# A change to a kernel

A Trainium2 kernel in raw Bass. Each change is traced through the code before it is run; then its result is given, and at the end why.

## The inputs

From the reference program:

~~~python
kernel_name = 'mk_xattn_ffn_d1_seqx_r8_09ea27'
~~~

The reference program's inputs, by name, type and shape:

~~~text
x: float32 [16, 64, 256]
ctx_2048: float32 [16, 64, 256]
L0_xattn_w: float32 [256]
L0_xattn_u: float32 [256]
L0_ffn_gate_w: float32 [256, 32]
L0_ffn_w_gate: float32 [32, 256, 96]
L0_ffn_w_up: float32 [32, 256, 96]
L0_ffn_w_down: float32 [32, 96, 256]
~~~

## The kernel

This version passes the check below. Parts that the changes do not touch are left out, as marked.

~~~python
from contextlib import ExitStack
import concourse.bass as bass
from concourse import mybir
F32 = mybir.dt.float32
F32R = mybir.dt.float32r
BF16 = mybir.dt.bfloat16
ALU = mybir.AluOpType
ACT = mybir.ActivationFunctionType
AX = mybir.AxisListType
P = 128
TOP = 8
EPS = 1e-5
LIMIT = 60.0
SEED = 2.0 ** -56
class Chain:
    def __init__(self, engine, sem):
        self.engine, self.sem, self.count, self.turn = engine, sem, 0, None
    def add(self, instruction):
        self.count += 1
        instruction.then_inc(self.sem, 1)
        return self.count if self.turn is None else self.turn * self.per_turn + self.count
    def wait(self, value):
        self.engine.wait_ge(self.sem, value)
    def link(self, instruction):
        self.wait(self.add(instruction))
    def enter(self, turn, per_turn):
        self.turn, self.per_turn, self.entered = turn, per_turn, self.count
    def leave(self, turns):
        assert self.count - self.entered == self.per_turn, (self.count - self.entered, self.per_turn)
        self.count += (turns - 1) * self.per_turn
        self.turn = None
class Unit:
    def __init__(self, n, tile, tiles, slot, norms, capped):
        self.n, self.tile, self.tiles, self.slot = n, tile, tiles, slot
        self.first_norm, self.second_norm = norms or (None, None)
        self.capped = capped
def program(nc, x, ctx_in, decay, bonus, gate_w, w_gate, w_up, w_down, out):
    NB, S, C = x.shape
    E, _, INTER = w_gate.shape
    T = NB * S
    TILES = T // P
    HALF = T // 2
    HT = TILES // 2
    KT = C // P
    BPT = P // S
    NT = 2
    SP1 = S + 1
    CAP = 2 * (T * TOP // E)
    FT = E * INTER // P
    EG = 4
    GT = EG * INTER // P
    GF = EG * INTER
    GROUPS = E // EG
    assert GT * P == GF and CAP >= HALF and KT == 2 and GROUPS % 2 == 0
    PART = KT * GF
# ... lines 56 to 62 left out
    with ExitStack() as stack:
        def sb(name, shape, dt=F32):
            return stack.enter_context(nc.sbuf_tensor(name, shape, dt))
        def sem(name):
            return stack.enter_context(nc.semaphore(name))
# ... lines 68 to 74 left out
        table_in, table_out = sb("table_in", [P, 1]), sb("table_out", [P, 1])
        neg_half = sb("neg_half", [P, HT])
        decay_sb = sb("decay_sb", [P, KT])
        bonus_sb = sb("bonus_sb", [P, KT])
# ... lines 79 to 85 left out
        gate_lo = sb("gate_lo", [P, KT, E], F32R)
        x_sb = sb("x_sb", [P, TILES, C])
        ctx_sb = sb("ctx_sb", [P, HT, C])
        ctx_tile = sb("ctx_tile", [P, 1, C])
        x1 = sb("x1", [P, TILES, C])
        h_hi = sb("h_hi", [P, KT, T], F32R)
        h_lo = sb("h_lo", [P, KT, T], F32R)
        route = sb("route", [3 * E, T], BF16)
        counts = sb("counts", [P, E])
        def sets(name, shape, dt=F32):
            return [sb(f"{name}{i}", shape(n), dt) for i, n in enumerate((NT, NT, 1))]
        PAIRS = BPT * KT
        stats, mv = sets("stats", lambda n: [P, n, 6]), sets("mv", lambda n: [P, n, 2])
        var, rstd = sets("var", lambda n: [P, n]), sets("rstd", lambda n: [P, n])
        normed = sets("normed", lambda n: [P, n, C])
        keys, values = (sets(name, lambda n: [P, n * PAIRS, SP1]) for name in ("keys", "values"))
        state = sets("state", lambda n: [P, 2, n * PAIRS, SP1])
        num, den = (sets(name, lambda n: [P, n * PAIRS, S]) for name in ("num", "den"))
        inv = [sb(f"inv{i}", [P, NT * PAIRS, S]) for i in range(2)]
        mixed = sets("mixed", lambda n: [P, KT * n * P])
        def route_sets(name, shape, dt=F32):
            return [sb(f"{name}{i}", shape(n), dt) for i, n in enumerate((HT, 1))]
        expd, replaced, rank, wts, rest = (
            route_sets(name, lambda n: [P, n, E]) for name in ("expd", "replaced", "rank", "wts", "rest"))
        top, neg_max = route_sets("top", lambda n: [P, n, TOP]), route_sets("neg_max", lambda n: [P, n])
        top_sum = route_sets("top_sum", lambda n: [P, 2, n])
        mask = route_sets("mask", lambda n: [P, n, E], BF16)
        parts = route_sets("parts", lambda n: [P, n, 3 * E], BF16)
        tile_hi = sb("tile_hi", [P, KT, P], F32R)
        tile_lo = sb("tile_lo", [P, KT, P], F32R)
# ... lines 116 to 124 left out
        bank = [stack.enter_context(nc.psum_tensor(f"bank{i}", [P, 512], F32)) for i in range(8)]
# ... lines 126 to 134 left out
        x_landed = [sem(f"x_landed{i}") for i in range(3)]
# ... lines 136 to 139 left out
        pool_chain, dve_chain, act_chain = sem("pool_chain"), sem("dve_chain"), sem("act_chain")
# ... lines 141 to 144 left out
        var_ready, rstd_ready = sem("var_ready"), sem("rstd_ready")
        k_normed, k_turned, v_turned = sem("k_normed"), sem("k_turned"), sem("v_turned")
        keys_ready, den_ready, inv_ready = sem("keys_ready"), sem("den_ready"), sem("inv_ready")
        mixed_ready, mixed_turned = sem("mixed_ready"), sem("mixed_turned")
        h_normed, h_turned, h_hi_ready, h_lo_ready = sem("h_normed"), sem("h_turned"), sem("h_hi_ready"), sem("h_lo_ready")
# ... lines 150 to 157 left out
        first_units = [Unit(n, NT * n, NT, n, (n, n + 3), False) for n in range(2)]
        LATER = HT
        def later(n):
            return Unit(n, n + 2, 1, 2, (n * 2, n * 2 + 1), True)
        early = Unit(2, HT, 1, 2, (2, 5), True)
        first_routed = Unit(0, 0, HT, 0, None, False)
        early_routed = Unit(1, HT, 1, 1, None, True)
        def later_routed(n):
            return Unit(n - 1, n + 2, 1, 1, None, True)
        ROUTED = 1 + LATER
        TURNS = GROUPS // 2
        STEPS = GROUPS * GT
        TURN_STEPS = 2 * GT
        def raw_parts(slot, part):
            r = raw[slot][:, part, :]
            if part < 2:
                return r.rearrange("p (e k i) -> p k e i", e=EG, k=KT)
            return r
        def split_view(w, slot, part):
            v = w[slot][:, part, :]
            if part < 2:
                return v.rearrange("p (k e i) -> p k e i", e=EG, k=KT)
            return v
        def up_weight(w, slot, part, k, j):
            at = k * GF + j * P
            return w[slot][:, part, at:at + P]
        def down_weight(w, slot, j, m):
            return w[slot][:, 2, j * C:(j + 1) * C].rearrange("p (c k) -> p k c", k=KT)[:, m, :]
        block = stack.enter_context(nc.Block())
        @block.sync
        def _(sp):
            sp.dma_start(x_sb[:, 0:1, :], xt[:, 0:1, :]).then_inc(x_landed[0], 16)
            sp.dma_start(x_sb[:, NT:2 * NT, :], xt[:, NT:2 * NT, :]).then_inc(x_landed[1], 16)
            sp.dma_start(ctx_sb[:, NT:2 * NT, :], ct[:, NT:2 * NT, :]).then_inc(ctx_landed[1], 16)
            sp.dma_start(x_sb[:, HT:, :], xt[:, HT:, :]).then_inc(x_landed[2], 16)
            def load(slot, group):
                experts = bass.ds(group * EG, EG)
                for part, w in ((0, wg_dram), (1, wu_dram)):
                    sp.dma_start(raw[slot][:, part, :].rearrange("p (e n) -> p e n", e=EG),
                                 w[:, experts, :]).then_inc(raw_landed[slot], 16)
                sp.dma_start(raw[slot][:, 2, :].rearrange("p (n c) -> p n c", n=GT),
                             wd_dram[:, bass.ds(group * GT, GT), :]).then_inc(raw_landed[slot], 16)
            sp.dma_start(ctx_tile[:], ct[:, HT:HT + 1, :]).then_inc(tile_landed, 16)
            load(0, 0)
            load(1, 1)
            def load_context(n):
                sp.wait_ge(v_turned, n)
                sp.dma_start(ctx_tile[:], ct[:, bass.ds(n + 2, 1), :]).then_inc(tile_landed, 16)
            def reload(half, slot, it, group):
                done = it * 6 + (half * GROUPS + slot + 1) * 3
                sp.wait_ge(w_hi_ready, done)
                sp.wait_ge(w_lo_ready, done)
                load(slot, group)
# ... lines 211 to 219 left out
            for quarter in range(4):
                sp.wait_ge(out_ready, quarter + 1)
                tiles = slice(quarter * NT, (quarter + 1) * NT)
                sp.dma_start(ot[:, tiles, :], x1[:, tiles, :]).then_inc(out_stored, 16)
            sp.wait_ge(out_stored, 64)
        @block.gpsimd
        def _(pool):
            pool.sem_inc(t_lo_ready, 1)
            chain = Chain(pool, pool_chain)
            pool.memset(ident[:], 0.0)
            pool.memset(ident_bf[:], 0.0)
            pool.memset(expert3[:], 0.0)
            pool.memset(zeros_bf[:], 0.0)
            pool.memset(ones_bf[:], 1.0)
            chain.link(pool.memset(earlier[:], 1.0))
            pool.affine_select(out=ident[:], in_=ident[:], compare_op=ALU.not_equal, fill=1.0, base=0,
                               pattern=[[-1, P]], channel_multiplier=1).then_inc(consts_ready, 1)
            pool.affine_select(out=ident_bf[:], in_=ident_bf[:], compare_op=ALU.not_equal, fill=1.0, base=0,
                               pattern=[[-1, P]], channel_multiplier=1)
            pool.affine_select(out=earlier[:], in_=earlier[:], compare_op=ALU.is_gt, fill=0.0, base=0,
                               pattern=[[1, P]], channel_multiplier=-1)
            for part in range(3):
                chain.link(pool.affine_select(out=expert3[:], in_=expert3[:], compare_op=ALU.not_equal, fill=1.0,
                                              base=-part * E, pattern=[[-1, E]], channel_multiplier=1))
            pool.memset(neg_half[:], -0.5).then_inc(consts_ready, 1)
            def split_low(slot, part, group):
                pool.wait_ge(w_hi_ready, group * 3 + part + 1)
                if not isinstance(group, int) or group >= 2:
                    pool.wait_ge(down_done, (group - 1) * GT + 2)
                pool.tensor_tensor(split_view(wlo, slot, part), raw_parts(slot, part),
                                   split_view(whi, slot, part).bitcast(F32), ALU.subtract).then_inc(w_lo_ready, 1)
            pool.wait_ge(consts_ready, 2)
            def power(u, norm):
                pool.wait_ge(var_ready, norm + 1)
                pool.tensor_tensor(rstd[u.slot][:], var[u.slot][:], neg_half[:, 0:u.tiles], ALU.pow).then_inc(rstd_ready, 1)
            def keep_low(u):
                pool.wait_ge(h_lo_ready, u.n + 1)
                pool.tensor_copy(h_lo[:, :, bass.ds(u.tile * P, P)], tile_lo[:].bitcast(F32)).then_inc(h_lo_kept, 1)
            for u in (*first_units, early):
                power(u, u.first_norm)
            for part in range(3):
                split_low(0, part, 0)
            for u in first_units:
                power(u, u.second_norm)
            power(early, early.second_norm)
            def product_low(n, k):
                pool.wait_ge(t_hi_ready, n + 2)
                pool.wait_ge(down_done, n + 1)
                pool.tensor_tensor(t_lo[k % 2][:], t_sb[:], t_hi[k % 2][:].bitcast(F32), ALU.subtract).then_inc(t_lo_ready, 1)
            def turn(half, it, front, back, final=False):
                for k in range(TURN_STEPS):
                    if not final or k < TURN_STEPS - 1:
                        product_low(it * TURN_STEPS + (half * STEPS + k), k)
                    if front and k == 0:
                        power(front, front.first_norm)
                    if front and k == 5:
                        power(front, front.second_norm)
                    ahead = k // GT + 1
                    if ahead == 1 or not final:
                        split_low(ahead % 2, k % GT, it * 2 + (half * GROUPS + ahead))
                    if back and k == 0:
                        keep_low(back)
            with pool.Fori(0, TURNS - 1) as it:
                turn(0, it, later(it + 3), later(it + 2))
            turn(0, TURNS - 1, None, later(TURNS + 1))
            with pool.Fori(0, TURNS - 1) as it:
                turn(1, it, None, None)
            turn(1, TURNS - 1, None, None, final=True)
        @block.scalar
        def _(act):
            act.dma_start(x_sb[:, 1:NT, :], xt[:, 1:NT, :]).then_inc(x_landed[0], 16)
            act.dma_start(decay_sb[:], decay.rearrange("(p k) -> p k", k=KT)).then_inc(small_landed, 16)
            act.dma_start(bonus_sb[:], bonus.rearrange("(p k) -> p k", k=KT)).then_inc(small_landed, 16)
            act.dma_start(ctx_sb[:, 0:NT, :], ct[:, 0:NT, :]).then_inc(ctx_landed[0], 16)
            act.dma_start(gate_sb[:], gate_w.rearrange("(p k) e -> p k e", k=KT)).then_inc(gate_landed, 16)
            act.sem_inc(t_hi_ready, 1)
            act.sem_inc(silu_fetched, 1)
            chain = Chain(act, act_chain)
            def decay_factors():
                act.wait_ge(small_landed, 32)
                act.wait_ge(zeroed, 1)
                for n, table in zip((NT, 1), factors):
                    for k in range(KT):
                        rows = table[:, k * n * BPT:(k + 1) * n * BPT, 1:]
                        nc.scalar.activation(rows, rows, ACT.Exp, bias=decay_sb[:, k:k + 1]).then_inc(factors_ready, 1)
                act.wait_ge(shift_ready, 1)
                nc.scalar.activation(gain[:], near[:], ACT.Exp).then_inc(factors_ready, 1)
            def exps(u):
                act.wait_ge(k_turned if u.slot < 2 else v_turned, u.n + 1)
                per, cols = u.tiles * BPT, u.tiles * P
                for k in range(KT):
                    fr = k_ps[u.slot][:, k * cols:(k + 1) * cols].rearrange("p (b s) -> p b s", s=S)
                    last = nc.scalar.activation(keys[u.slot][:, k * per:(k + 1) * per, 1:], fr, ACT.Exp,
                                                bias=shift[:, k:k + 1])
                last.then_inc(keys_ready, 1)
            def invert():
                for u in first_units:
                    act.wait_ge(den_ready, u.n + 1)
                    chain.link(nc.scalar.activation(inv[u.slot][:], den[u.slot][:], ACT.Ln))
                    nc.scalar.activation(inv[u.slot][:], inv[u.slot][:], ACT.Exp, scale=-1.0).then_inc(inv_ready, 1)
            def spread_experts():
                act.wait_ge(consts_ready, 2)
                nc.scalar.activation(spread[:], expert3[:, :, None].to_broadcast([3 * E, E, INTER]), ACT.Copy).then_inc(tables_ready, 1)
            def take_h(u):
                act.wait_ge(h_turned, u.n + 1)
                cols = u.tiles * P
                fr = h_ps[u.slot][:, 0:KT * cols].rearrange("p (k t) -> p k t", k=KT)
                if u.slot < 2:
                    at = u.tile * P
                    nc.scalar.activation(h_hi[:, :, at:at + cols], fr, ACT.Copy).then_inc(h_hi_ready, 1)
                else:
                    nc.scalar.activation(tile_hi[:], fr, ACT.Copy).then_inc(h_hi_ready, 1)
                    act.wait_ge(h_hi_ready, u.n + 1)
                    nc.scalar.activation(h_hi[:, :, bass.ds(u.tile * P, P)], tile_hi[:].bitcast(F32), ACT.Copy)
            def route_exps(u):
                act.wait_ge(max_ready, u.n + 1)
                for t in range(u.tiles):
                    last = nc.scalar.activation(expd[u.slot][:, t, :], logits_ps[u.slot][:, t * E:(t + 1) * E], ACT.Exp,
                                                bias=neg_max[u.slot][:, t:t + 1])
                last.then_inc(expd_ready, 1)
            def take_route(u):
                act.wait_ge(parts_turned, u.n + 1)
                cols = u.tiles * P
                fr = parts_ps[u.slot][0:3 * E, 0:cols]
                nc.scalar.activation(route[:, bass.ds(u.tile * P, cols)], fr, ACT.Copy).then_inc(route_ready, 1)
            def fetch_silu(n):
                act.wait_ge(silu_fetched, n + 1)
                nc.scalar.activation(table_out[:], table_in[:], ACT.Silu).then_inc(silu_fetched, 1)
            def split_high(slot, part, group):
                act.wait_ge(raw_landed[slot], group * 24 + (48 - slot * 24))
                if not isinstance(group, int) or group >= 2:
                    act.wait_ge(down_done, (group - 1) * GT + 2)
                nc.scalar.activation(split_view(whi, slot, part), raw_parts(slot, part), ACT.Copy).then_inc(w_hi_ready, 1)
            nc.scalar.preload_act_table_set("natural_log_exp_and_others")
            decay_factors()
            for u in first_units:
                exps(u)
            act.wait_ge(gate_landed, 16)
            nc.scalar.activation(gate_hi[:], gate_sb[:], ACT.Copy).then_inc(gate_hi_ready, 1)
            for part in range(3):
                split_high(0, part, 0)
            exps(early)
            invert()
            spread_experts()
            for u in first_units:
                take_h(u)
            route_exps(first_routed)
            def step(n, k, between=None):
                act.wait_ge(g_ready, n + 1)
                act.wait_ge(t1_ready, n + 1)
                nc.scalar.activation(s_sb[:], g_ps[k % 2][:], ACT.Silu).then_inc(s_ready, 1)
                if between:
                    between()
                act.wait_ge(t_ready, n + 2)
                act.wait_ge(down_done, n + 1)
                nc.scalar.activation(t_hi[k % 2][:], t_sb[:], ACT.Copy).then_inc(t_hi_ready, 1)
            def turn(half, it, front, back, routed, first_turn=False, final=False):
                def all_exps():
                    if back:
                        route_exps(routed)
                    if front:
                        exps(front)
                    fetch_silu(it * 2)
                beside = {2: all_exps}
                if first_turn:
                    beside[0] = lambda: take_route(first_routed)
                    beside[1] = lambda: take_h(back)
                if half == 0 and not first_turn:
                    fetch_silu(it * 2 - 1)
                for k in range(TURN_STEPS):
                    step(it * TURN_STEPS + (half * STEPS + k), k, beside.get(k) if half == 0 else None)
                    if back and k == 0 and not first_turn:
                        take_h(back)
                    ahead = k // GT + 1
                    if ahead == 1 or not final:
                        split_high(ahead % 2, k % GT, it * 2 + (half * GROUPS + ahead))
                    if back and k == TURN_STEPS - 1:
                        take_route(routed)
            def take_y(half):
                act.wait_ge(down_done, (half + 1) * STEPS + 2)
                if half:
                    act.wait_ge(y_turned, 2)
                for q in range(2):
                    cols = slice(q * NT * P, (q + 1) * NT * P)
                    nc.scalar.activation(y_sb[:, 0, cols], y_ps[0][:, cols], ACT.Copy).then_inc(y_copied[0], 1)
            turn(0, 0, later(3), later(2), later_routed(2), first_turn=True)
            with act.Fori(1, TURNS - 1) as it:
                turn(0, it, later(it + 3), later(it + 2), later_routed(it + 2))
            turn(0, TURNS - 1, None, later(TURNS + 1), later_routed(TURNS + 1))
            take_y(0)
            with act.Fori(0, TURNS - 1) as it:
                turn(1, it, None, None, None)
            turn(1, TURNS - 1, None, None, None, final=True)
            take_y(1)
        @block.tensor
        def _(pe):
            def turn_kv(u):
                if u is first_units[0]:
                    pe.wait_ge(consts_ready, 1)
                pe.wait_ge(k_normed, u.n + 1)
                if u.slot < 2:
                    context = ctx_sb[:, u.tile:u.tile + u.tiles, :]
                else:
                    pe.wait_ge(tile_landed, (u.n - 1) * 16)
                    if u is not early:
                        pe.wait_ge(h_normed, u.n)
                    context = ctx_tile[:]
                for to, src, turned in ((k_ps[u.slot], normed[u.slot][:], k_turned), (v_ps[u.slot], context, v_turned)):
                    if turned is v_turned and u.slot < 2:
                        pe.wait_ge(ctx_landed[u.slot], 16)
# ... lines 430 to 435 left out
            def turn_mixed(u):
                pe.wait_ge(mixed_ready, u.n + 1)
                for t in range(u.tiles):
                    for k in range(KT):
                        at = (t * KT + k) * P
                        last = nc.tensor.transpose(mixed_ps[u.slot][:, at:at + P],
                                                   mixed[u.slot][:, (k * u.tiles + t) * P:(k * u.tiles + t + 1) * P], ident[:])
                last.then_inc(mixed_turned, 1)
            def turn_h(u):
                pe.wait_ge(h_normed, u.n + 1)
                if u.slot == 2:
                    pe.wait_ge(route_ready, u.n - 1)
                for t in range(u.tiles):
                    rows = normed[u.slot][:, t, :].rearrange("p (c k) -> p k c", k=KT)
                    for k in range(KT):
                        at = (k * u.tiles + t) * P
                        last = nc.tensor.transpose(h_ps[u.slot][:, at:at + P], rows[:, k, :], ident[:])
                last.then_inc(h_turned, 1)
            def logits(u):
                if u is first_routed:
                    pe.wait_ge(gate_ready, 1)
                for t in range(u.tiles):
                    if t % NT == 0:
                        pe.wait_ge(h_hi_ready, u.n + (t // NT + 1 if u is first_routed else 2))
                        pe.wait_ge(h_lo_ready, u.n + (t // NT + 1 if u is first_routed else 2))
                    if u is first_routed:
                        cols = slice((u.tile + t) * P, (u.tile + t + 1) * P)
# ... lines 463 to 484 left out
            def turn_parts(u):
                pe.wait_ge(parts_ready, u.n + 1)
                to = parts_ps[u.slot]
                for t in range(u.tiles):
                    last = nc.tensor.transpose(to[0:3 * E, t * P:(t + 1) * P], parts[u.slot][:, t, :], ident_bf[:])
                last.then_inc(parts_turned, 1)
            def project(n, half, part, slot, j, odd, group):
# ... lines 492 to 501 left out
                for i, (w, h, k) in enumerate(terms):
                    last = nc.tensor.matmul(ps[:], up_weight(w, slot, part, k, j), h[:, k, tokens],
                                            start=(i == 0), stop=(i == len(terms) - 1))
                last.then_inc(ready, 1)
            def weights(n, half, tile):
                pe.wait_ge(t1_ready, n + 1)
                nc.tensor.matmul(w_ps[:], spread[:].rearrange("p e i -> p (e i)")[:, bass.ds(tile * P, P)],
                                 route[:, half * HALF:(half + 1) * HALF], start=True, stop=True).then_inc(w_turned, 1)
# ... lines 510 to 522 left out
            def keep_clock(count):
                for i in range(count):
                    nc.tensor.matmul(bank[7][:], zeros_bf[:, 0:P], zeros_bf[:], start=(i == 0), stop=(i == count - 1))
            def start_sums():
                for m in range(KT):
                    nc.tensor.matmul(y_ps[m][:], zeros_bf[:, 0:P], zeros_bf[:], start=True, stop=False)
            def turn_output(half):
                if half:
                    pe.wait_ge(out_ready, 2)
                for q in range(2):
                    for k in range(KT):
                        pe.wait_ge(y_copied[k], half * 2 + q + 1)
                    for t in range(NT):
                        for k in range(KT):
                            at, token = (t * KT + k) * P, (q * NT + t) * P
                            last = nc.tensor.transpose(out_ps[q][:, at:at + P], y_sb[:, k, token:token + P], ident[:])
                    last.then_inc(y_turned, 1)
            def turn(half, it, front, back, routed, first_turn=False, last_turn=False):
                for k in range(TURN_STEPS):
                    n = it * TURN_STEPS + (half * STEPS + k)
                    slot, j = k // GT, k % GT
                    final = half == 1 and last_turn and k == TURN_STEPS - 1
                    if final:
                        weights(n, half, it * TURN_STEPS + k)
                    if half or not first_turn or k:
                        project(n, half, 1, slot, j, k % 2, it * 2 + (half * GROUPS + slot))
                    if back and first_turn and k == 1:
                        project(n + 1, half, 0, 0, 2, 0, 0)
                        turn_h(back)
                    if first_turn and k == 0:
                        pe.wait_ge(route_ready, ROUTED if half else 1)
                        if half == 0:
                            pe.wait_ge(tables_ready, 1)
                    if not final:
                        weights(n, half, it * TURN_STEPS + k)
                    if front and k == 1:
                        turn_kv(front)
                    if back and k == 1:
                        logits(routed)
                    if back and k == 3:
                        ranks(routed)
                    if front and k == 5:
                        turn_mixed(front)
                    if back and k == 5:
                        turn_parts(routed)
                    if half == 0 and first_turn and k == 0:
                        keep_clock(5)
                    elif half == 0 and first_turn and k == 1:
                        pass
                    elif k < TURN_STEPS - 1 or not last_turn:
                        project(n + 1, half, 0, (k + 1) // GT % 2, (k + 1) % GT, (k + 1) % 2,
                                it * 2 + (half * GROUPS + (k + 1) // GT))
                    elif half == 0:
                        pe.wait_ge(h_lo_kept, LATER)
                        project(n + 1, 1, 0, 0, 0, 0, GROUPS)
                    if k > 0:
                        down(n - 1, (k - 1) // GT, (k - 1) % GT, (k - 1) % 2, it * 2 + (half * GROUPS + (k - 1) // GT))
                    elif not first_turn:
                        down(n - 1, 1, GT - 1, 1, None)
                    else:
                        if half:
                            turn_output(0)
                        start_sums()
                    if back and k == 0 and not first_turn:
                        turn_h(back)
# ... lines 588 to 613 left out
            with pe.Fori(1, TURNS - 1) as it:
                turn(1, it, None, None, None)
            turn(1, TURNS - 1, None, None, None, last_turn=True)
            down(2 * STEPS - 1, 1, GT - 1, 1, None, last_step=True)
            turn_output(1)
        @block.vector
        def _(dve):
            dve.sem_inc(t1_ready, 1)
            dve.sem_inc(t_ready, 1)
            chain = Chain(dve, dve_chain)
            link = chain.link
            for table in factors:
                last = nc.vector.memset(table[:], 0.0)
# ... lines 627 to 629 left out
            nc.vector.memset(counts[:], 0.0)
            link(nc.vector.memset(table_in[:], 0.0))
            def settle():
                dve.sem_inc(settled, 1)
            def link_settled(instruction):
                chain.link(instruction)
                settle()
            def norm_stats(src, *units):
                for u in units:
                    for t in range(u.tiles):
                        last = nc.vector.bn_stats(stats[u.slot][:, t, :], src[:, u.tile + t, :])
                link_settled(last)
                for u in units:
                    for t in range(u.tiles):
                        last = nc.vector.bn_aggr(mv[u.slot][:, t, :], stats[u.slot][:, t, :])
                link(last)
                for u in units:
                    nc.vector.tensor_scalar(var[u.slot][:], mv[u.slot][:, :, 1], EPS, None, ALU.add).then_inc(var_ready, 1)
            def norm_apply(u, src, ready, norm):
                dve.wait_ge(rstd_ready, norm + 1)
                for t in range(u.tiles):
                    last = nc.vector.tensor_scalar(normed[u.slot][:, t, :], src[:, u.tile + t, :], mv[u.slot][:, t, 0:1],
                                                   rstd[u.slot][:, t:t + 1], ALU.subtract, ALU.mult)
                last.then_inc(ready, 1)
            def stats_x(u):
                dve.wait_ge(x_landed[u.slot], 32 if u.slot == 0 else 16)
                norm_stats(x_sb, u)
            def norm_x(u):
                norm_apply(u, x_sb, k_normed, u.first_norm)
            def bonus_parts():
                dve.wait_ge(small_landed, 32)
                nc.vector.tensor_scalar(near[:], bonus_sb[:], LIMIT, -LIMIT, ALU.min, ALU.max)
                link(nc.vector.tensor_scalar(shrink[:], bonus_sb[:], -1.0, 0.0, ALU.mult, ALU.min))
                nc.vector.tensor_scalar(shift[:], shrink[:], -LIMIT, None, ALU.max).then_inc(shift_ready, 1)
            def flat(a):
                return a.rearrange("p b s -> p (b s)")
            def recur(u):
                s, per = u.slot, u.tiles * BPT
                by_decay = flat(factors[0 if s < 2 else 1][:])
                dve.wait_ge(keys_ready, u.n + 1)
                dve.wait_ge(v_turned, u.n + 1)
                v = v_ps[s][:, 0:KT * u.tiles * P].rearrange("p (b s) -> p b s", s=S)
                nc.vector.tensor_scalar(values[s][:, :, 0:1], v[:, :, 0:1], SEED, None, ALU.mult)
                weighed = chain.add(nc.vector.tensor_tensor(values[s][:, :, 1:], keys[s][:, :, 1:], v, ALU.mult))
                dve.wait_ge(factors_ready, 2 * KT + 1)
                q_done = chain.add(nc.vector.tensor_tensor_scan(flat(state[s][:, 1]), by_decay, flat(keys[s][:]), 0.0, ALU.mult, ALU.add))
                chain.wait(weighed)
                p_done = chain.add(nc.vector.tensor_tensor_scan(flat(state[s][:, 0]), by_decay, flat(values[s][:]), 0.0, ALU.mult, ALU.add))
                for to, now, before, done in ((den, keys, state[s][:, 1], q_done), (num, values, state[s][:, 0], p_done)):
                    chain.wait(done)
                    for k in range(KT):
                        rows = slice(k * per, (k + 1) * per)
                        last = nc.vector.scalar_tensor_tensor(out=to[s][:, rows, :], in0=now[s][:, rows, 1:], scalar=gain[:, k:k + 1],
                                                              in1=before[:, rows, 0:S], op0=ALU.mult, op1=ALU.add)
                    if to is den and s < 2:
                        last.then_inc(den_ready, 1)
                    else:
                        done = chain.add(last)
                return done
            def invert(u, done):
                chain.wait(done)
                link(nc.vector.reciprocal(den[u.slot][:], den[u.slot][:]))
            def recur_and_invert(u):
                invert(u, recur(u))
            def mix(u):
                s = u.slot
                if s < 2:
                    y = keys[s][:, :, 1:]
                    dve.wait_ge(inv_ready, u.n + 1)
                    link(nc.vector.tensor_tensor(y, den[s][:], inv[s][:], ALU.mult))
                    link(nc.vector.scalar_tensor_tensor(out=den[s][:], in0=y, scalar=2.0, in1=inv[s][:],
                                                        op0=ALU.subtract, op1=ALU.mult))
                nc.vector.tensor_tensor(mixed[s][:].rearrange("p (b s) -> p b s", s=S), num[s][:], den[s][:],
                                        ALU.mult).then_inc(mixed_ready, 1)
            def add_mixed(*units):
                for u in units:
                    dve.wait_ge(mixed_turned, u.n + 1)
                    for t in range(u.tiles):
                        y = mixed_ps[u.slot][:, t * C:(t + 1) * C].rearrange("p (k c) -> p c k", k=KT)
                        last = nc.vector.tensor_tensor(x1[:, u.tile + t, :].rearrange("p (c k) -> p c k", k=KT),
                                                       x_sb[:, u.tile + t, :].rearrange("p (c k) -> p c k", k=KT), y,
                                                       ALU.subtract if u.slot < 2 else ALU.add)
                link_settled(last)
                norm_stats(x1, *units)
            def norm_h(u):
                norm_apply(u, x1, h_normed, u.second_norm)
            def h_low(u):
                dve.wait_ge(h_hi_ready, u.n + 1)
                cols = slice(u.tile * P, (u.tile + u.tiles) * P) if u.slot < 2 else None
                fr = h_ps[u.slot][:, 0:KT * u.tiles * P].rearrange("p (k t) -> p k t", k=KT)
                hi, lo = (h_hi[:, :, cols], h_lo[:, :, cols]) if u.slot < 2 else (tile_hi[:], tile_lo[:])
                nc.vector.tensor_tensor(lo, fr, hi.bitcast(F32), ALU.subtract).then_inc(h_lo_ready, 1)
            def largest(u):
                dve.wait_ge(logits_ready, u.n + 1)
                n = slice(0, u.tiles)
                lg = logits_ps[u.slot][:, 0:u.tiles * E].rearrange("p (n e) -> p n e", e=E)
                nc.vector.tensor_reduce(neg_max[u.slot][:, n], lg, AX.X, ALU.max, negate=True).then_inc(max_ready, 1)
            def choose(u):
# ... lines 728 to 733 left out
                for t in range(u.tiles):
                    nc.vector.match_replace(out=replaced[u.slot][:, t, :], in_to_replace=top[u.slot][:, t, :],
                                            in_values=expd[u.slot][:, t, :], imm_value=-1.0)
                link(nc.vector.reduce_sum(top_sum[u.slot][:, 0, n], top[u.slot][:, n, :], AX.X))
                nc.vector.reciprocal(top_sum[u.slot][:, 1, n], top_sum[u.slot][:, 0, n])
                nc.vector.tensor_scalar(mask[u.slot][:, n, :], replaced[u.slot][:, n, :], 0.0, None, ALU.is_lt).then_inc(mask_ready, 1)
                dve.wait_ge(mask_ready, u.n + 1)
                for t in range(u.tiles):
                    last = nc.vector.scalar_tensor_tensor(out=wts[u.slot][:, t, :], in0=expd[u.slot][:, t, :],
                                                          scalar=top_sum[u.slot][:, 1, t:t + 1], in1=mask[u.slot][:, t, :],
                                                          op0=ALU.mult, op1=ALU.mult)
                link(last)
            def weigh(u):
                s, n = u.slot, slice(0, u.tiles)
                def count():
                    dve.wait_ge(ranks_ready, u.n + 1)
                    link(nc.vector.tensor_tensor(counts[:], counts[:], ranks_ps[s][:, u.tiles * E:(u.tiles + 1) * E], ALU.add))
                if u.capped:
                    dve.wait_ge(ranks_ready, u.n + 1)
                    for t in range(u.tiles):
                        last = nc.vector.tensor_tensor(rank[s][:, t, :], ranks_ps[s][:, t * E:(t + 1) * E], counts[:], ALU.add)
                    link(last)
                    link(nc.vector.scalar_tensor_tensor(out=wts[s][:, n, :], in0=rank[s][:, n, :], scalar=float(CAP),
                                                        in1=wts[s][:, n, :], op0=ALU.is_lt, op1=ALU.mult))
                    count()
                part = [parts[s][:, n, i * E:(i + 1) * E] for i in range(3)]
                first = chain.add(nc.vector.tensor_copy(part[0], wts[s][:, n, :]))
                if not u.capped:
                    count()
                chain.wait(first)
                link(nc.vector.tensor_tensor(rest[s][:, n, :], wts[s][:, n, :], part[0], ALU.subtract))
                link(nc.vector.tensor_copy(part[1], rest[s][:, n, :]))
                nc.vector.tensor_tensor(part[2], rest[s][:, n, :], part[1], ALU.subtract).then_inc(parts_ready, 1)
            for u in first_units:
                stats_x(u)
            bonus_parts()
            for u in first_units:
                norm_x(u)
            stats_x(early)
            recur(first_units[0])
            norm_x(early)
            recur(first_units[1])
            for u in first_units:
                mix(u)
            add_mixed(*first_units)
            in_hand = recur(early)
            for u in first_units:
                norm_h(u)
            dve.wait_ge(gate_hi_ready, 1)
            nc.vector.tensor_tensor(gate_lo[:], gate_sb[:], gate_hi[:].bitcast(F32), ALU.subtract).then_inc(gate_ready, 1)
            invert(early, in_hand)
            for u in first_units:
                h_low(u)
            mix(early)
            largest(first_routed)
            choose(first_routed)
            weigh(first_routed)
            def step(n, k):
                dve.wait_ge(w_turned, n + 1)
                dve.wait_ge(s_ready, n + 1)
                dve.wait_ge(t_ready, n + 1)
                nc.vector.tensor_tensor(t1_sb[:], w_ps[:], s_sb[:], ALU.mult).then_inc(t1_ready, 1)
                dve.wait_ge(t1_ready, n + 2)
                dve.wait_ge(u_ready, n + 1)
                dve.wait_ge(t_hi_ready, n + 1)
                dve.wait_ge(t_lo_ready, n + 1)
                nc.vector.tensor_tensor(t_sb[:], u_ps[:], t1_sb[:], ALU.mult).then_inc(t_ready, 1)
            def turn(half, it, front, back, routed, first_turn=False):
                beside = {0: [(stats_x, front), (h_low, back), (norm_x, front)],
                          1: [(largest, routed)], 2: [(choose, routed)], 3: [(recur_and_invert, front)],
                          4: [(mix, front), (weigh, routed)], 5: [(add_mixed, front), (norm_h, front)]}
                if first_turn:
                    beside[0] = [(add_mixed, early), (norm_h, early)] + beside[0]
                for k in range(TURN_STEPS):
                    step(it * TURN_STEPS + (half * STEPS + k), k)
                    for stage, u in beside.get(k, []):
                        if u:
                            stage(u)
            LINKS = 20
            def take_y(half):
                dve.wait_ge(down_done, (half + 1) * STEPS + 2)
                if half:
                    dve.wait_ge(y_turned, 2)
                for q in range(2):
                    cols = slice(q * NT * P, (q + 1) * NT * P)
                    nc.vector.tensor_copy(y_sb[:, 1, cols], y_ps[1][:, cols]).then_inc(y_copied[1], 1)
            def add_output(half):
                for q in range(2):
                    dve.wait_ge(y_turned, half * 2 + q + 1)
                    for t in range(NT):
                        y = out_ps[q][:, t * C:(t + 1) * C].rearrange("p (k c) -> p c k", k=KT)
                        rows = x1[:, half * HT + q * NT + t, :].rearrange("p (c k) -> p c k", k=KT)
                        last = nc.vector.tensor_tensor(rows, rows, y, ALU.add)
                    last.then_inc(out_ready, 1)
            turn(0, 0, later(3), later(2), later_routed(2), first_turn=True)
            with dve.Fori(0, TURNS - 2) as again:
                chain.enter(again, LINKS)
                turn(0, again + 1, later(again + 4), later(again + 3), later_routed(again + 3))
            chain.leave(TURNS - 2)
            turn(0, TURNS - 1, None, later(TURNS + 1), later_routed(TURNS + 1))
            take_y(0)
            turn(1, 0, None, None, None)
# ... lines 836 to 840 left out
            dve.wait_ge(down_done, 2 * STEPS)
            nc.vector.tensor_tensor(t_lo[1][:], t_sb[:], t_hi[1][:].bitcast(F32), ALU.subtract).then_inc(t_lo_ready, 1)
            take_y(1)
            add_output(1)
_INS = ['x', 'ctx_2048', 'L0_xattn_w', 'L0_xattn_u', 'L0_ffn_gate_w', 'L0_ffn_w_gate', 'L0_ffn_w_up', 'L0_ffn_w_down']
_OUTS = [((16, 64, 256), 'float32')]
def kernel(**inputs):
# ... lines 848 to 853 left out
    for name in _INS:
        a = _np.ascontiguousarray(inputs[name])
        arrays[f"in_{name}_dram"] = a
        args.append(nc.dram_tensor(f"in_{name}_dram", a.shape, _mybir.dt.from_np(a.dtype), kind="ExternalInput").ap())
    for i, (shape, dtype) in enumerate(_OUTS):
        dt = _mybir.dt.from_np(_np.dtype(dtype))
        args.append(nc.dram_tensor(f"out_{i}_dram", shape, dt, kind="ExternalOutput").ap())
# ... lines 861 to 865 left out
~~~

## The check

Each version is built for the chip and then run in the instruction-level simulator with its race detector on. The run must end, and the outputs must be finite and agree with the reference within bounds. A version can fail by a data race, a semaphore race, a deadlock, NaN or inf, wrong values, a read of memory that it has not written, or a refusal by the build. The simulator fills memory that was never written with NaN and refuses most reads of bytes that still belong to an earlier tile.

## Change 1, to the kernel above

~~~diff
--- before.py
+++ after.py
@@ -97,6 +97,7 @@
         PAIRS = BPT * KT
         stats, mv = sets("stats", lambda n: [P, n, 6]), sets("mv", lambda n: [P, n, 2])
         var, rstd = sets("var", lambda n: [P, n]), sets("rstd", lambda n: [P, n])
+        neg_mean, offset = sets("neg_mean", lambda n: [P, n]), sets("offset", lambda n: [P, n])
         normed = sets("normed", lambda n: [P, n, C])
         keys, values = (sets(name, lambda n: [P, n * PAIRS, SP1]) for name in ("keys", "values"))
         state = sets("state", lambda n: [P, 2, n * PAIRS, SP1])
@@ -251,7 +252,13 @@
             pool.wait_ge(consts_ready, 2)
             def power(u, norm):
                 pool.wait_ge(var_ready, norm + 1)
-                pool.tensor_tensor(rstd[u.slot][:], var[u.slot][:], neg_half[:, 0:u.tiles], ALU.pow).then_inc(rstd_ready, 1)
+                if u.slot == 2 and u is not early:
+                    if norm is u.first_norm:
+                        pool.wait_ge(h_normed, u.n)
+                    else:
+                        pool.wait_ge(k_normed, u.n + 1)
+                chain.link(pool.tensor_tensor(rstd[u.slot][:], var[u.slot][:], neg_half[:, 0:u.tiles], ALU.pow))
+                pool.tensor_tensor(offset[u.slot][:], neg_mean[u.slot][:], rstd[u.slot][:], ALU.mult).then_inc(rstd_ready, 1)
             def keep_low(u):
                 pool.wait_ge(h_lo_ready, u.n + 1)
                 pool.tensor_copy(h_lo[:, :, bass.ds(u.tile * P, P)], tile_lo[:].bitcast(F32)).then_inc(h_lo_kept, 1)
@@ -280,7 +287,9 @@
                     if back and k == 0:
                         keep_low(back)
             with pool.Fori(0, TURNS - 1) as it:
+                chain.enter(it, 2)
                 turn(0, it, later(it + 3), later(it + 2))
+            chain.leave(TURNS - 1)
             turn(0, TURNS - 1, None, later(TURNS + 1))
             with pool.Fori(0, TURNS - 1) as it:
                 turn(1, it, None, None)
@@ -312,6 +321,18 @@
                     last = nc.scalar.activation(keys[u.slot][:, k * per:(k + 1) * per, 1:], fr, ACT.Exp,
                                                 bias=shift[:, k:k + 1])
                 last.then_inc(keys_ready, 1)
+            def norm_apply(u, src, ready, norm):
+                act.wait_ge(rstd_ready, norm + 1)
+                for t in range(u.tiles):
+                    tile = u.tile + t
+                    last = nc.scalar.activation(normed[u.slot][:, t, :], src[:, bass.ds(tile, 1), :] if u.slot == 2 else src[:, tile, :],
+                                                ACT.Identity, bias=offset[u.slot][:, t:t + 1], scale=rstd[u.slot][:, t:t + 1])
+                last.then_inc(ready, 1)
+            def norm_x(u):
+                act.wait_ge(x_landed[u.slot], 32 if u.slot == 0 else 16)
+                norm_apply(u, x_sb, k_normed, u.first_norm)
+            def norm_h(u):
+                norm_apply(u, x1, h_normed, u.second_norm)
             def invert():
                 for u in first_units:
                     act.wait_ge(den_ready, u.n + 1)
@@ -353,7 +374,10 @@
             nc.scalar.preload_act_table_set("natural_log_exp_and_others")
             decay_factors()
             for u in first_units:
+                norm_x(u)
+            for u in first_units:
                 exps(u)
+            norm_x(early)
             act.wait_ge(gate_landed, 16)
             nc.scalar.activation(gate_hi[:], gate_sb[:], ACT.Copy).then_inc(gate_hi_ready, 1)
             for part in range(3):
@@ -361,6 +385,8 @@
             exps(early)
             invert()
             spread_experts()
+            for u in first_units:
+                norm_h(u)
             for u in first_units:
                 take_h(u)
             route_exps(first_routed)
@@ -382,7 +408,7 @@
                     fetch_silu(it * 2)
                 beside = {2: all_exps}
                 if first_turn:
-                    beside[0] = lambda: take_route(first_routed)
+                    beside[0] = lambda: (take_route(first_routed), norm_h(early))
                     beside[1] = lambda: take_h(back)
                 if half == 0 and not first_turn:
                     fetch_silu(it * 2 - 1)
@@ -393,6 +419,10 @@
                     ahead = k // GT + 1
                     if ahead == 1 or not final:
                         split_high(ahead % 2, k % GT, it * 2 + (half * GROUPS + ahead))
+                    if front and k == (1 if first_turn else 0):
+                        norm_x(front)
+                    if front and k == TURN_STEPS - 1:
+                        norm_h(front)
                     if back and k == TURN_STEPS - 1:
                         take_route(routed)
             def take_y(half):
@@ -644,18 +674,13 @@
                         last = nc.vector.bn_aggr(mv[u.slot][:, t, :], stats[u.slot][:, t, :])
                 link(last)
                 for u in units:
+                    if src is x_sb and u.slot == 2 and u is not early:
+                        dve.wait_ge(rstd_ready, u.first_norm)
+                    nc.vector.tensor_scalar(neg_mean[u.slot][:], mv[u.slot][:, :, 0], -1.0, None, ALU.mult)
                     nc.vector.tensor_scalar(var[u.slot][:], mv[u.slot][:, :, 1], EPS, None, ALU.add).then_inc(var_ready, 1)
-            def norm_apply(u, src, ready, norm):
-                dve.wait_ge(rstd_ready, norm + 1)
-                for t in range(u.tiles):
-                    last = nc.vector.tensor_scalar(normed[u.slot][:, t, :], src[:, u.tile + t, :], mv[u.slot][:, t, 0:1],
-                                                   rstd[u.slot][:, t:t + 1], ALU.subtract, ALU.mult)
-                last.then_inc(ready, 1)
             def stats_x(u):
                 dve.wait_ge(x_landed[u.slot], 32 if u.slot == 0 else 16)
                 norm_stats(x_sb, u)
-            def norm_x(u):
-                norm_apply(u, x_sb, k_normed, u.first_norm)
             def bonus_parts():
                 dve.wait_ge(small_landed, 32)
                 nc.vector.tensor_scalar(near[:], bonus_sb[:], LIMIT, -LIMIT, ALU.min, ALU.max)
@@ -711,8 +736,6 @@
                                                        ALU.subtract if u.slot < 2 else ALU.add)
                 link_settled(last)
                 norm_stats(x1, *units)
-            def norm_h(u):
-                norm_apply(u, x1, h_normed, u.second_norm)
             def h_low(u):
                 dve.wait_ge(h_hi_ready, u.n + 1)
                 cols = slice(u.tile * P, (u.tile + u.tiles) * P) if u.slot < 2 else None
@@ -767,18 +790,13 @@
             for u in first_units:
                 stats_x(u)
             bonus_parts()
-            for u in first_units:
-                norm_x(u)
             stats_x(early)
             recur(first_units[0])
-            norm_x(early)
             recur(first_units[1])
             for u in first_units:
                 mix(u)
             add_mixed(*first_units)
             in_hand = recur(early)
-            for u in first_units:
-                norm_h(u)
             dve.wait_ge(gate_hi_ready, 1)
             nc.vector.tensor_tensor(gate_lo[:], gate_sb[:], gate_hi[:].bitcast(F32), ALU.subtract).then_inc(gate_ready, 1)
             invert(early, in_hand)
@@ -799,11 +817,11 @@
                 dve.wait_ge(t_lo_ready, n + 1)
                 nc.vector.tensor_tensor(t_sb[:], u_ps[:], t1_sb[:], ALU.mult).then_inc(t_ready, 1)
             def turn(half, it, front, back, routed, first_turn=False):
-                beside = {0: [(stats_x, front), (h_low, back), (norm_x, front)],
+                beside = {0: [(stats_x, front), (h_low, back)],
                           1: [(largest, routed)], 2: [(choose, routed)], 3: [(recur_and_invert, front)],
-                          4: [(mix, front), (weigh, routed)], 5: [(add_mixed, front), (norm_h, front)]}
+                          4: [(mix, front), (weigh, routed)], 5: [(add_mixed, front)]}
                 if first_turn:
-                    beside[0] = [(add_mixed, early), (norm_h, early)] + beside[0]
+                    beside[0] = [(add_mixed, early)] + beside[0]
                 for k in range(TURN_STEPS):
                     step(it * TURN_STEPS + (half * STEPS + k), k)
                     for stage, u in beside.get(k, []):
~~~

### Trace

1. Hunks in order.
   - New `neg_mean0..2` and `offset0..2`, each `[P, n]` fp32, n = 2, 2, 1.
   - Pool `power`: slot-2 waits on `h_normed` or `k_normed`, a linked pow into `rstd`, then a product into `offset` carrying `rstd_ready`.
   - Pool loop: `chain.enter(it, 2)` and `chain.leave(TURNS - 1)`.
   - ACT gains `norm_apply`, `norm_x`, `norm_h`, with calls before the turns and at k = 0, 1, 5.
   - DVE `norm_stats`: a slot-2 wait on `rstd_ready` and a write of `neg_mean`.
   - DVE loses all `norm_apply` calls and their `rstd_ready` waits.

2. Constants. The input is (16, 64, 256): T = 1024, TILES = 8, HT = 4. `split_low(ahead % 2, k % GT, …)` covers three parts, so GT = 3 and TURN_STEPS = 6. The new tensors need only 4n bytes per partition each, so the growth is small.

3. Pool chain. Before the loop there are 1 memset, 3 selects and 6 powers: count 10. While the loop is traced the two powers return `it*2 + 11` and `it*2 + 12`. At `it` = 0 the waits are 11 and 12; at `it` = 1, 13 and 14. `leave` sees a difference of 2 and adds `(TURNS - 2) * 2`. The final turn has `front` None and adds no link. `offset` therefore reads a completed `rstd`.

4. Is the `is` test sound? `later(n)` builds `n * 2` once and stores it in `first_norm`; the call passes that same object. `second_norm` is another object, so the else branch is taken. Both branches are right for register expressions too.

5. Who writes `neg_mean` before Pool reads it? DVE writes it directly before `var`, whose increment is `var_ready`. The Trainium skill gives VectorE a strict FIFO queue and says a next op not held may start earlier; increments on engine instructions fire on completion. The printed `near` write is published the same way, by the later `shift_ready`. The input `mv` is completed by `link(last)`. The simulator's in-order treatment of DVE is what this rests on, and no line contradicts it.

6. Can DVE overwrite `neg_mean` or `var` while Pool reads? `later(3)` waits `rstd_ready >= 6`: norms 0 to 5 are done, including early's 5. A middle unit `later(5)` waits 10, so 8 and 9 of `later(4)` are done. The second write in a unit follows `mixed_turned`, hence `mixed_ready`, `keys_ready`, `v_turned`, `k_normed` and finally the first `rstd_ready`. For slots 0 and 1 the same path runs through `k_turned`. Closed.

7. Can Pool overwrite `rstd` or `offset` while ACT reads? For `later(3)`, u.n = 3 and `h_normed >= 3` means early's `norm_h` is finished. The second norm waits `k_normed >= 4`, so `norm_x(later(3))` is finished. Early's second power needs `var_ready` 6, after its `mixed_turned`, which follows `k_normed` 3. The first units follow the same path. Closed by data flow rather than by queue order.

8. Is `normed[2]` free when ACT writes it? On ordinary turns `take_h(back)` waits `h_turned` at k = 0 before `norm_x(front)`. On the first turn `take_h(early)` sits in step 1, and `norm_x(front)` comes after that step. `norm_h(front)` follows a second `rstd_ready` that lies beyond `turn_kv`'s reads. Before the loop, `norm_h` on slots 0 and 1 follows `add_mixed`, past `k_turned`.

9. Does the first turn deadlock? ACT step 0 raises `s_ready`, takes the route, then waits `rstd_ready` 6. That needs DVE past step 0 and `add_mixed(early)`. DVE step 0 needs `w_turned` 1, freed by the route copy, and `t_hi_ready >= 1`, the initial increment. `turn_mixed(early)` is in no printed turn branch and must precede the k = 1 `turn_h(early)`, so it lies in the left-out PE lines before the turn. Nothing there can need ACT's later work in step 0.
   At k = 1, PE stops in `turn_kv(later(3))` on `k_normed` 4, ahead of `down(0)`. ACT step 1 waits `down_done >= 2`. `take_y` waits `STEPS + 2` after STEPS downs, so the count starts at 2 and ACT passes. DVE step 1 already has `weights(1)`. Pool's power ran after `product_low(0)`, needing `t_hi_ready` 2 and `var_ready` 7. `norm_x` then releases PE.

10. Middle and last turns. At k = 0 ACT publishes `t_hi`, takes `h`, then waits for Pool's power, which needs only that `t_hi` and DVE's `stats_x`. At k = 5 ACT has issued `t_hi` and its split before `norm_h`; Pool's `product_low` and power can run, and PE's `turn_mixed` precedes `down(n-1)`. DVE's next-turn step waits `s_ready`, but `add_mixed` comes first. The last half-0 turn has no `front`. Startup also closes: `stats_x(early)` precedes both recurrences, so `norm_x(early)` on ACT needs no later ACT work.

11. Which orders went with DVE's `k_normed`? It used to imply `h_low(back)` had finished reading `h_ps[2]`; now, on ordinary turns, it implies only `stats_x(front)`. Would `turn_kv`'s write collide? The bank map is left out. `exps` waits `v_turned` rather than `k_turned` for slot 2, which fits k and v sharing one bank; two 256-column outputs fill its 512 columns. `turn_h` waits `route_ready` and `logits` waits `h_lo_ready`, which fits h sharing a different bank with routing. So the printed waits point away from a conflict, without proving the bank map. `h_normed` still follows DVE's `add_mixed`, which protects mixed.

12. `tile_lo` loses `norm_apply`'s `rstd_ready` wait too, but `h_low` follows `h_hi_ready`, `h_turned`, `h_normed` and the second power, which Pool issues after `keep_low`. `chain.link` there waits for Pool's work after it.

13. Operands. Pool touches SBUF only. ACT takes `[P, 1]` fp32 scale and bias pointers, and the Trainium skill gives `func(scale * in + bias)`. Identity is a cheap filler function. The slot-2 source is `[P, 1, C]` against `[P, C]`: equal element counts, but the builder's shape check is not visible. The algebra x·r − m·r is equivalent, with a small rounding change; `LINKS` stays valid since no DVE link was removed.

14. Forecast: passing is most likely. The riskiest new access is Pool's rewrite of `rstd[2]`/`offset[2]` under ACT's reads, closed by `pool.wait_ge(h_normed, u.n)` and `pool.wait_ge(k_normed, u.n + 1)`. Residual risk lies first in the unit-dimension source at build time, then in the unseen bank map.

Verdict before the run: it passes the check (chance of passing: 80 in 100).

### Result

The version passed the check. It also gave the right result on a Trainium2 chip.

## Why change 1 passed

A near version failed with a data race:

~~~text
RaceCondition: Single-core race (core 0)
READ(rstd2) without proper synchronization with prior op WRITE(rstd2) which is Pool instruction #52, but this READ is only synchronized with Pool instructions through #49.
Prior Instruction I-281 :  PL TensorTensor wait:S[h_normed]>=R[Pool_tmp_273] out=[dt.float32@rstd2_set:[[1, 128], [1, 1]]] in=[dt.float32@var2_set:[[1, 128], [1, 1]], dt.float32@neg_half_set:[[4, 128], [1, 1]]] op=AluOpType.pow  update:S[pool_chain]++1
[cut]
~~~

From that version to this one:

~~~diff
--- before.py
+++ after.py
@@ -288,5 +288,7 @@
                         keep_low(back)
             with pool.Fori(0, TURNS - 1) as it:
+                chain.enter(it, 2)
                 turn(0, it, later(it + 3), later(it + 2))
+            chain.leave(TURNS - 1)
             turn(0, TURNS - 1, None, later(TURNS + 1))
             with pool.Fori(0, TURNS - 1) as it:
~~~

What the repair mends is the new dependency inside Pool's `power`: the pow writes `rstd`, and the next Pool product reads it into `offset`. `chain.link` must wait for that pow's own increment on every trip.

Ten links precede the loop, and each trip adds two. With `chain.enter(it, 2)`, `add` returns `it*2 + 11` and `it*2 + 12`: 11 and 12, then 13 and 14, then 15 and 16 over the three trips. `chain.leave(TURNS - 1)` checks that two links were traced and advances the count by 4.

Without those lines, `self.turn` is None and the traced waits stay at 11 and 12. By the second trip the semaphore already holds 12, so the wait passes before the new pow finishes. The message fits: the prior write is the pow I-281, waiting on `h_normed`, so it is the first norm of a later unit, and the read is synchronized only through Pool #49, not #52. The reader is not named; likely it is the `offset` product, on the second trip.

The counting rule comes from the code (`Chain.add`); the demand for synchronization comes from the message. How the near version would behave on a chip is not run; this version gave the right result there.

The trace in hindsight. Step 3 decided it: it ran the chain values by hand and closed the risk that the near version shows.

Step 6 is false in "A middle unit `later(5)`": four `back` units make TURNS 4, so the fronts are 3, 4, 5 and 5 is the last; its wait of 10 is right.

Step 10 is false in "needs only that `t_hi` and DVE's `stats_x`": `power` also waits `h_normed` for `u.n`, and `product_low` ahead of it waits `down_done` for `n + 1`.

Step 14 ranked Pool's rewrite of `rstd[2]` under ACT's reads riskiest; the near run failed on the stale wait after the pow instead.

Steps 9 and 11 guessed at left-out lines: `turn_mixed(early)`, the start of `down_done`, the bank map. The pass settles those doubts for the simulator and step 13's source-shape doubt for the build.

To carry over. When a change adds a counted self-wait inside a rolled loop, work out the wait value on the second trip, and check that the counter's loop entry gives the number of links per trip.
